# A change to a kernel

A Trainium2 kernel in Tile for eight cores. Each change is traced through the code before it is run; then its result is given, and at the end why.

## The inputs

From the reference program:

~~~python
kernel_name = 'mk_adaln_d1_jaxref_r8_43be52'
~~~

The reference program's inputs, by name, type and shape, before any split over the cores:

~~~text
L0_attn_x: bfloat16 [8, 512, 128]
L0_attn_Wq: bfloat16 [128, 1024]
L0_attn_Wk: bfloat16 [128, 1024]
L0_attn_Wv: bfloat16 [128, 1024]
L0_attn_Wo: bfloat16 [1024, 128]
L0_attn_bo: bfloat16 [128]
L0_ffn_Wqkv: bfloat16 [6, 128, 3072]
L0_ffn_q_scale: bfloat16 [6, 64]
L0_ffn_k_scale: bfloat16 [6, 64]
L0_ffn_Wo: bfloat16 [6, 1024, 128]
L0_ffn_ln_g: bfloat16 [6, 128]
L0_ffn_ln_b: bfloat16 [6, 128]
L0_ffn_W1: bfloat16 [6, 128, 682]
L0_ffn_b1: bfloat16 [6, 682]
L0_ffn_W2: bfloat16 [6, 341, 128]
L0_ffn_b2: bfloat16 [6, 128]
L0_c: bfloat16 [8, 128]
L0_wmod: bfloat16 [128, 768]
~~~

## The kernel

This version passes the check below.

~~~python
import math
import numpy as np
import ml_dtypes
import concourse.bass as bass
from concourse import mybir
BF = mybir.dt.bfloat16
F32 = mybir.dt.float32
I32 = mybir.dt.int32
ALU = mybir.AluOpType
AF = mybir.ActivationFunctionType
PSUM = bass.MemoryType.PSUM
T, C, H, D, W = 512, 128, 16, 64, 32
NB = T // 128
L = 6
HP = 300
HID = 341
CH = [(0, 128), (128, 128), (256, 85)]
EPS = 1e-5
def input_shard_spec():
    b = ("core_a", "core_b", "hbm")
    return {"L0_attn_x": (b, None, None), "L0_c": (b, None)}
def _rope_tables():
    half = np.arange(0, D, 2, dtype=np.float64)
    inv = 1.0 / 10000.0 ** (half / D)
    t = np.arange(T, dtype=np.float64)
    n = 256 if T == 256 else T
    fr = t[:, None] * inv[None, :]
    fr = np.concatenate([fr, fr], -1)
    base = (half + 0.4 * D) / (1.4 * D)
    power = (t - n // 2) / (W // 2)
    sc = base[None, :] ** power[:, None]
    sc = np.concatenate([sc, sc], -1)
    sgn = np.concatenate([-np.ones(D // 2), np.ones(D // 2)])[None, :]
    cos, sin = np.cos(fr), np.sin(fr) * sgn
    tab = np.stack([cos * sc, cos / sc, sin * sc, sin / sc], 1)
    tab = tab.reshape(NB, 128, 4, D).transpose(1, 0, 2, 3)
    return np.ascontiguousarray(tab.reshape(128, NB * 4 * D)).astype(np.float32)
def _const_bf():
    ident = np.eye(128)
    cen = np.eye(128) - 1.0 / 128
    avg = np.full((128, 128), 1.0 / 128)
    ones = np.ones((128, 128))
    sel = np.zeros((128, 2))
    sel[:64, 0] = 1
    sel[64:, 1] = 1
    p = np.arange(128)[:, None] % 64
    c = np.arange(96)[None, :]
    mask = np.tile(np.where((c >= p) & (c <= p + 32), 0.0, -1e30), (1, 4))
    dup = (np.arange(128)[None, :] % 64 == p).astype(float)
    cm = np.where(np.arange(128)[:, None] > np.arange(128)[None, :], -1e30, 0.0)
    m = np.concatenate([ident, cen, avg, ones, sel, dup, mask, cm], 1)
    return m.astype(np.float32).astype(ml_dtypes.bfloat16)
def kernel(tc, ins, outs):
    nc = tc.nc
    V, A, P, PE = nc.vector, nc.scalar, nc.gpsimd, nc.tensor
    cb_d = nc.inline_tensor(_const_bf(), name="cb_const")
    rope_d = nc.inline_tensor(_rope_tables(), name="rope_const")
    with tc.tile_pool(name="persist", bufs=1) as pp:
        cb = pp.tile([128, 128 * 6 + 2 + 384], BF, name="cb")
        ident, cen, avg, ones = (cb[:, 128 * i:128 * i + 128] for i in range(4))
        sel = cb[:, 512:514]
        dup = cb[:, 514:642]
        mask = cb[:, 642:1026]
        cmask = cb[:, 1026:1154]
        xin = pp.tile([128, NB, C], BF, name="xin")
        nc.scalar.dma_start(out=xin[:], in_=ins["L0_attn_x"][0].rearrange("(j p) d -> p j d", p=128))
        crow = pp.tile([1, 128], BF, name="crow")
        nc.sync.dma_start(out=crow[:], in_=ins["L0_c"][:, :])
        nc.sync.dma_start(out=cb[:], in_=cb_d[:, :])
        wmod = pp.tile([128, 768], BF, name="wmod")
        nc.scalar.dma_start(out=wmod[:], in_=ins["L0_wmod"][:, :])
        vec = pp.tile([32, 128], BF, name="vec")
        b1r = pp.tile([6, 2 * HID], BF, name="b1r")
        qsr = pp.tile([1, 2, L * D], BF, name="qsr")
        wo0 = pp.tile([128, 8, 128], BF, name="wo0")
        rope = pp.tile([128, NB, 4, D], F32, name="rope")
        V.memset(vec[:], 0.0)
        nc.gpsimd.dma_start(out=vec[0:6, :], in_=ins["L0_ffn_ln_g"][:, :])
        nc.gpsimd.dma_start(out=vec[6:12, :], in_=ins["L0_ffn_ln_b"][:, :])
        nc.gpsimd.dma_start(out=vec[12:18, :], in_=ins["L0_ffn_b2"][:, :])
        nc.gpsimd.dma_start(out=vec[18:19, :], in_=ins["L0_attn_bo"][:].unsqueeze(0))
        nc.gpsimd.dma_start(out=b1r[:], in_=ins["L0_ffn_b1"][:, :])
        nc.gpsimd.dma_start(out=qsr[:, 0], in_=ins["L0_ffn_q_scale"][:, :].rearrange("l d -> (l d)").unsqueeze(0))
        nc.gpsimd.dma_start(out=qsr[:, 1], in_=ins["L0_ffn_k_scale"][:, :].rearrange("l d -> (l d)").unsqueeze(0))
        wo, w1, w2 = [], [], []
        for l in range(L):
            wo.append(pp.tile([128, 8, 128], BF, name=f"wo{l}"))
            w1.append(pp.tile([128, 2 * HID], BF, name=f"w1{l}"))
            w2.append(pp.tile([128, 3, 128], BF, name=f"w2{l}"))
        def load_layer(l):
            nc.sync.dma_start(out=wo[l][:], in_=ins["L0_ffn_Wo"][l].rearrange("(k p) d -> p k d", p=128))
            nc.sync.dma_start(out=w1[l][:], in_=ins["L0_ffn_W1"][l])
            nc.sync.dma_start(out=w2[l][:, 0:2], in_=ins["L0_ffn_W2"][l][0:256, :].rearrange("(k p) d -> p k d", p=128))
            nc.sync.dma_start(out=w2[l][0:85, 2], in_=ins["L0_ffn_W2"][l][256:341, :])
        y = pp.tile([128, NB, C], BF, name="y")
        epst = pp.tile([128, 2], F32, name="epst")
        V.memset(epst[:, 0:1], EPS)
        V.memset(epst[:, 1:2], 10.0 * math.log(2.0))
        A.preload_act_table_set("natural_log_exp_and_others")
        vcol = pp.tile([128, 32], F32, name="vcol")
        vbf = pp.tile([128, 32], BF, name="vbf")
        b1c = pp.tile([128, L, 6], F32, name="b1c")
        b1p = pp.tile([128, L, 6], F32, name="b1p")
        mod = pp.tile([128, 8], F32, name="mod")
        scb = pp.tile([128, 2, 2, L, D], BF, name="scb")
        sg = pp.tile([128, 8], F32, name="sg")
        sgb = pp.tile([128, 2], BF, name="sgb")
        sgn = pp.tile([128, 2], F32, name="sgn")
        gab = pp.tile([128, 2], F32, name="gab")
        rec_all = pp.tile([128, L + 1, NB, 16], F32, name="rec_all")
        def body(safe, tag):
            with tc.tile_pool(name="ps" + tag, bufs=1, space=PSUM) as ps, \
                 tc.tile_pool(name="res" + tag, bufs=2) as res, \
                 tc.tile_pool(name="wk" + tag, bufs=2) as wk, \
                 tc.tile_pool(name="lay" + tag, bufs=2) as lay, \
                 tc.tile_pool(name="one" + tag, bufs=1) as one:
                def pj():
                    return ps.tile([128, 512], F32, name="pj", tag="pj", bufs=3)
                def tp():
                    return ps.tile([128, 1024], BF, name="tp", tag="ms", bufs=2)
                def sp():
                    return ps.tile([128, 2, 512], F32, name="sp", tag="sp", bufs=1)
                def op():
                    return ps.tile([128, 512], F32, name="op", tag="op", bufs=1)
                def ms():
                    return ps.tile([128, 512], F32, name="ms", tag="ms", bufs=2)
                vbuf, pbuf = [], []
                for i in range(6):
                    t = one.tile([128, 16, 65], BF, name=f"v{i}")
                    P.memset(t[:, :, 64:65], 1.0)
                    vbuf.append(t)
                for i in range(2):
                    pbuf.append(one.tile([128, 16, 256], BF, name=f"pb{i}"))
                def load_nle():
                    return A.preload_act_table_set("natural_log_exp_and_others")
                def layernorm(src_bf):
                    xc = ms()
                    PE.matmul(xc[:, 0:256], lhsT=cen, rhs=src_bf, start=True, stop=True)
                    sq = wk.tile([128, 256], BF, name="lnsq", tag="lnsq")
                    A.activation(sq[:], xc[:, 0:256], AF.Square)
                    PE.matmul(xc[:, 256:512], lhsT=avg, rhs=sq[:], start=True, stop=True)
                    ln = wk.tile([128, 256], F32, name="lnln", tag="lnln")
                    A.activation(ln[:], xc[:, 256:512], AF.Ln, bias=epst[:, 0:1])
                    A.activation(ln[:], ln[:], AF.Exp, scale=-0.5)
                    return xc, ln
                def make_xs(xf, xs, h):
                    a, b = 256 * h, 256 * h + 256
                    V.tensor_copy(xs[0:64, a:b], xf[0:64, a:b])
                    e = min(b, T - 1)
                    V.tensor_copy(xs[64:128, a + 1:e + 1], xf[64:128, a:e])
                def out_T(on, ot, jj):
                    pt = tp()
                    for p in range(8):
                        PE.transpose(pt[:, 128 * p:128 * p + 128], on[:, 128 * p:128 * p + 128], ident)
                    A.copy(ot[:, :, 128 * jj:128 * jj + 128], pt[:].rearrange("p (k t) -> p k t", k=8))
                def normalise(o, rec, on_ap):
                    o4 = o[:, 0:260].rearrange("p (i x) -> p i x", i=4)
                    V.reciprocal(rec, o4[:, :, 64])
                    V.tensor_tensor(on_ap, o4[:, :, 0:64], rec.unsqueeze(2).to_broadcast([128, 4, 64]), ALU.mult)
                S = {}
                wq0 = lay.tile([128, 3, 1024], BF, name="wq0", tag="wqkv")
                for i, nm in ((2, "Wv"), (0, "Wq"), (1, "Wk")):
                    nc.sync.dma_start(out=wq0[:, i], in_=ins["L0_attn_" + nm][:, :])
                if not safe:
                    nc.scalar.dma_start(out=wo0[:], in_=ins["L0_attn_Wo"][:, :].rearrange("(k p) d -> p k d", p=128))
                    nc.sync.dma_start(out=rope[:], in_=rope_d[:, :].rearrange("p (j k d) -> p j k d", j=NB, k=4))
                    for l in range(L):
                        load_layer(l)
                    pc = tp()
                    PE.transpose(pc[:, 0:1], crow[:], ident[0:1, 0:1])
                    V.tensor_scalar(sg[:, 0:1], pc[:, 0:1], -1.0, 87.0, ALU.mult, ALU.min)
                    V.tensor_copy(sg[:, 4:5], pc[:, 0:1])
                    A.activation(sg[:, 1:2], sg[:, 0:1], AF.Exp)
                    V.tensor_scalar(sg[:, 1:2], sg[:, 1:2], 1.0, None, ALU.add)
                    V.reciprocal(sg[:, 2:3], sg[:, 1:2])
                    V.tensor_tensor(sg[:, 3:4], sg[:, 2:3], sg[:, 4:5], ALU.mult)
                    V.tensor_copy(sgb[:, 0:1], sg[:, 3:4])
                    V.tensor_tensor(sgb[:, 1:2], sg[:, 3:4], sgb[:, 0:1], ALU.subtract)
                    pm = ms()
                    for k in range(6):
                        for i in range(2):
                            PE.matmul(pm[:, k:k + 1], lhsT=wmod[:, 128 * k:128 * k + 128], rhs=sgb[:, i:i + 1], start=(i == 0), stop=(i == 1))
                    m3 = mod[:, 0:6].rearrange("p (g k) -> p g k", k=3)
                    pm3 = pm[:, 0:6].rearrange("p (g k) -> p g k", k=3)
                    V.tensor_copy(m3[:, :, 0], pm3[:, :, 0])
                    V.tensor_scalar(m3[:, :, 1], pm3[:, :, 1], 1.0, None, ALU.add)
                    V.tensor_scalar(sgn[:], pm3[:, :, 2], 0.0, 2.0, ALU.is_ge, ALU.mult)
                    V.tensor_scalar(sgn[:], sgn[:], -1.0, None, ALU.add)
                    V.tensor_scalar(gab[:], pm3[:, :, 2], -1.0, 0.25, ALU.mult, ALU.max)
                    V.tensor_tensor(gab[:], pm3[:, :, 2], gab[:], ALU.max)
                    V.tensor_tensor(m3[:, :, 2], sgn[:], gab[:], ALU.mult)
                st = wk.tile([128, NB, 6], F32, name="st", bufs=1)
                mv = wk.tile([128, NB, 2], F32, name="mv", bufs=1)
                for j in range(NB):
                    V.bn_stats(st[:, j], xin[:, j])
                    V.bn_aggr(mv[:, j], st[:, j])
                r0 = wk.tile([128, NB], F32, name="r0", bufs=1)
                A.activation(r0[:], mv[:, :, 1], AF.Ln, bias=epst[:, 0:1])
                A.activation(r0[:], r0[:], AF.Exp, scale=-0.5)
                xn0 = wk.tile([128, NB, C], BF, name="xn0", tag="m1")
                ph = tp()
                for j in range(NB):
                    V.tensor_scalar(xn0[:, j], xin[:, j], mv[:, j, 0:1], r0[:, j:j + 1], ALU.subtract, ALU.mult)
                    PE.transpose(ph[:, 128 * j:128 * j + 128], xn0[:, j], ident)
                hT = wk.tile([128, T], BF, name="hT", tag="m1")
                V.tensor_scalar(hT[:], ph[:, 0:512], mod[:, 1:2], mod[:, 0:1], ALU.mult, ALU.add)
                xT = one.tile([128, T], BF, name="xT")
                qk0 = lay.tile([128, 2, 8, T], BF, name="qk0", tag="qkT")
                x1 = one.tile([128, T], F32, name="x1")
                x1b = one.tile([128, T], BF, name="x1b")
                def proj0(p):
                    for i in range(2):
                        b = pj()
                        PE.matmul(b[:], lhsT=wq0[:, i, 128 * p:128 * p + 128], rhs=hT[:], start=True, stop=True)
                        (A.copy if i else V.tensor_copy)(qk0[:, i, p], b[:])
                def v0(j):
                    for i in range(2):
                        b = pj()
                        PE.matmul(b[:], lhsT=hT[:, 128 * j:128 * j + 128], rhs=wq0[:, 2, 512 * i:512 * i + 512], start=True, stop=True)
                        (A.copy if i else V.tensor_copy)(vbuf[j][:, 8 * i:8 * i + 8, 0:64], b[:].rearrange("p (h d) -> p h d", d=64))
                def pair0(h, p):
                    if p == 0:
                        S["on", h] = wk.tile([128, 2, 1024], BF, name="on0", tag="t1")
                    e = wk.tile([128, 2, 896], BF, name="e0", tag=("t2", "qn")[p % 2])
                    q0 = 256 * h
                    ko = 512 * h
                    groups = [[(0, 0, 256), (1, 256, 256)]] * h + [[(2 * h, 0, 256), (2 * h + 1, 256, 128)]]
                    for gi_, grp in enumerate(groups):
                        diag = gi_ == h
                        if p % 2 == 0:
                            st_ = sp()
                            sb = [st_[:, 0], st_[:, 1]]
                        else:
                            sb = [pj()[:], pj()[:]]
                        n = grp[-1][1] + grp[-1][2]
                        for par in range(2):
                            if diag:
                                for (i, o, w_) in grp:
                                    PE.matmul(sb[par][:, o:o + 128], lhsT=ident, rhs=cmask, start=(o == 0), stop=False, skip_group_check=True)
                        for (i, o, w_) in grp:
                            for par in range(2):
                                r = 64 * par
                                qq = q0 + 256 - w_
                                PE.matmul(sb[par][:, o:o + w_], lhsT=qk0[r:r + 64, 1, p, 128 * i:128 * i + 128],
                                          rhs=qk0[r:r + 64, 0, p, qq:qq + w_], start=not diag, stop=True, skip_group_check=True)
                        eo = 512 * gi_
                        if p % 2 == 0:
                            A.activation(e[:, :, eo:eo + n], st_[:, :, 0:n], AF.Exp, scale=0.125)
                        else:
                            for par in range(2):
                                A.activation(e[:, par, eo:eo + n], sb[par][:, 0:n], AF.Exp, scale=0.125)
                    o = op()
                    for jj in range(2):
                        j = 2 * h + jj
                        for par in range(2):
                            for i in range(j + 1):
                                c = 256 * i + (128 * jj if i <= 2 * h else 0)
                                k = 65 * (2 * jj + par)
                                PE.matmul(o[:, k:k + 65], lhsT=e[:, par, c:c + 128], rhs=vbuf[i][:, 2 * p + par], start=(i == 0), stop=(i == j))
                    o4 = o[:, 0:260].rearrange("p (j a x) -> p j a x", j=2, a=2)
                    rec = rec_all[:, L, 2 * h:2 * h + 2, 2 * p:2 * p + 2]
                    V.reciprocal(rec, o4[:, :, :, 64])
                    V.tensor_tensor(S["on", h][:, :, 128 * p:128 * p + 128].rearrange("p j (a d) -> p j a d", a=2), o4[:, :, :, 0:64],
                                    rec.unsqueeze(3).to_broadcast([128, 2, 2, 64]), ALU.mult)
                    if p == 7:
                        S["ot0"] = wk.tile([128, 8, 256], BF, name="ot0", tag="ot")
                        for jj in range(2):
                            out_T(S["on", h][:, jj], S["ot0"], jj)
                def prep2():
                    pt = tp()
                    PE.transpose(pt[:, 0:32], vec[:], ident[0:32, 0:32])
                    V.tensor_copy(vcol[:], pt[:, 0:32])
                    V.tensor_copy(vbf[:], pt[:, 0:32])
                    pb = tp()
                    for k in range(6):
                        off, n = CH[k % 3]
                        off += HID * (k // 3)
                        PE.transpose(pb[0:n, 8 * k:8 * k + 6], b1r[:, off:off + n], ident[0:6, 0:6])
                    for k in range(6):
                        n = CH[k % 3][1]
                        V.tensor_copy(b1p[0:n, :, k], pb[0:n, 8 * k:8 * k + 6])
                    for i in range(2):
                        pq = pj()
                        PE.matmul(pq[:, 0:L * D], lhsT=ones[0:1, :], rhs=qsr[:, i], start=True, stop=True)
                        A.copy(scb[:, 0, i].rearrange("p l d -> p (l d)"), pq[:, 0:L * D])
                    for s_ in range(2):
                        P.tensor_copy(scb[:, 1, :, :, 32 * s_:32 * s_ + 32], scb[:, 0, :, :, 32 - 32 * s_:64 - 32 * s_])
                def tail0(h):
                    c0 = slice(256 * h, 256 * h + 256)
                    po = ms()
                    for k in range(8):
                        PE.matmul(po[:, 0:256], lhsT=wo0[:, k], rhs=S["ot0"][:, k], start=(k == 0), stop=(k == 7))
                    tmp = wk.tile([128, 256], F32, name="tmp0", tag="f1")
                    V.tensor_scalar(tmp[:], po[:, 0:256], vcol[:, 18:19], mod[:, 2:3], ALU.add, ALU.mult)
                    V.tensor_tensor(x1[:, c0], tmp[:], xT[:, c0], ALU.add)
                    V.tensor_copy(x1b[:, c0], x1[:, c0])
                    if h == 0:
                        S["xf", 0] = res.tile([128, T], F32, name="xf", tag="xf")
                        S["xs", 0] = res.tile([128, T], BF, name="xs", tag="xs")
                        V.memset(S["xs", 0][64:128, 0:1], 0.0)
                    xc, rs = layernorm(x1b[:, c0])
                    t = wk.tile([128, 256], F32, name="lnt", tag="f1")
                    V.tensor_tensor(t[:], xc[:, 0:256], rs[:], ALU.mult)
                    V.tensor_scalar(S["xf", 0][:, c0], t[:], mod[:, 4:5], mod[:, 3:4], ALU.mult, ALU.add)
                    make_xs(S["xf", 0], S["xs", 0], h)
                def setup(l):
                    tab = lay.tile([128, NB, 4, D], BF, name="tab")
                    for k in range(4):
                        P.tensor_tensor(tab[:, :, k], rope[:, :, k],
                                        scb[:, k // 2, k % 2, l].unsqueeze(1).to_broadcast([128, NB, D]), ALU.mult)
                    w = lay.tile([128, 3072], BF, name="wqkv", tag="wqkv")
                    nc.sync.dma_start(out=w[:], in_=ins["L0_ffn_Wqkv"][l])
                    S["tab", l], S["w", l] = tab, w
                    if safe:
                        return
                    pw = pj()
                    for k in range(6):
                        off, n = CH[k % 3]
                        off += HID * (k // 3)
                        PE.matmul(pw[0:n, k:k + 1], lhsT=w1[l][:, off:off + n], rhs=vbf[:, 6 + l:7 + l], start=True, stop=True)
                    for n, ks in ((128, (0, 1)), (128, (3, 4)), (85, (2,)), (85, (5,))):
                        sl = slice(ks[0], ks[-1] + 1)
                        V.tensor_tensor(b1c[0:n, l, sl], pw[0:n, sl], b1p[0:n, l, sl], ALU.add)
                    P.tensor_scalar(w1[l][:], w1[l][:], vcol[:, l:l + 1], 1.0, ALU.mult, ALU.mult)
                def norms(l, j):
                    tk = slice(128 * j, 128 * j + 128)
                    xs, w = S["xs", l], S["w", l]
                    rn = wk.tile([128, 32], F32, name="rn", bufs=3)
                    sqs = []
                    for g in range(4):
                        b = pj()
                        for k in range(4):
                            p = 4 * g + k
                            PE.matmul(b[:, 128 * k:128 * k + 128], lhsT=w[:, 128 * p:128 * p + 128], rhs=xs[:, tk], start=True, stop=True)
                        sq = wk.tile([128, 512], BF, name="sq", bufs=5)
                        A.activation(sq[:], b[:], AF.Square)
                        sqs.append(sq)
                    ss = pj()
                    for p in range(16):
                        PE.matmul(ss[:, 2 * p:2 * p + 2], lhsT=sqs[p // 4][:, 128 * (p % 4):128 * (p % 4) + 128], rhs=sel, start=True, stop=True)
                    lns = wk.tile([128, 32], F32, name="lns")
                    V.tensor_scalar(lns[:], ss[:, 0:32], 1e-24, None, ALU.max)
                    A.activation(lns[:], lns[:], AF.Ln, scale=float(2.0 ** 20))
                    A.activation(rn[:], lns[:], AF.Exp, scale=-0.5, bias=epst[:, 1:2])
                    S["rn", l, j] = rn
                def prep(l, j):
                    xs, w, tab = S["xs", l], S["w", l], S["tab", l]
                    tk = slice(128 * j, 128 * j + 128)
                    if j == 0:
                        S["qkT", l] = lay.tile([128, 16, T], BF, name="qkT", tag="qkT")
                    qkT = S["qkT", l]
                    rn = S["rn", l, j]
                    qn = wk.tile([128, 2048], BF, name="qn")
                    for i in range(4):
                        b = pj()
                        PE.matmul(b[:], lhsT=xs[:, tk], rhs=w[:, 512 * i:512 * i + 512], start=True, stop=True)
                        V.tensor_tensor(qn[:, 512 * i:512 * i + 512].rearrange("p (h d) -> p h d", d=64),
                                        b[:].rearrange("p (h d) -> p h d", d=64),
                                        rn[:, 8 * i:8 * i + 8].unsqueeze(2).to_broadcast([128, 8, 64]), ALU.mult)
                    vt = vbuf[((l + 1) * NB + j) % 6]
                    for i in range(2):
                        b = pj()
                        PE.matmul(b[:], lhsT=xs[:, tk], rhs=w[:, 2048 + 512 * i:2560 + 512 * i], start=True, stop=True)
                        A.copy(vt[:, 8 * i:8 * i + 8, 0:64], b[:].rearrange("p (h d) -> p h d", d=64))
                    t1 = wk.tile([128, 2048], BF, name="t1")
                    t2 = wk.tile([128, 2048], BF, name="t2", tag="t2")
                    for q in range(2):
                        cs = slice(1024 * q, 1024 * q + 1024)
                        qv = qn[:, cs].rearrange("p (h d) -> p h d", h=16)
                        V.tensor_tensor(t1[:, cs].rearrange("p (h d) -> p h d", h=16), qv,
                                        tab[:, j, q].unsqueeze(1).to_broadcast([128, 16, 64]), ALU.mult)
                        t2v = t2[:, cs].rearrange("p (h d) -> p h d", h=16)
                        for s in range(2):
                            V.tensor_tensor(t2v[:, :, 32 * s:32 * s + 32], qv[:, :, 32 - 32 * s:64 - 32 * s],
                                            tab[:, j, 2 + q, 32 * s:32 * s + 32].unsqueeze(1).to_broadcast([128, 16, 32]), ALU.mult)
                        for g in range(2):
                            b = pj()
                            for p in range(4):
                                c = 1024 * q + 512 * g + 128 * p
                                PE.matmul(b[:, 128 * p:128 * p + 128], lhsT=t1[:, c:c + 128], rhs=ident, start=True, stop=False)
                                PE.matmul(b[:, 128 * p:128 * p + 128], lhsT=t2[:, c:c + 128], rhs=ident, start=False, stop=True)
                            A.copy(qkT[:, 8 * q + 4 * g:8 * q + 4 * g + 4, tk], b[:].rearrange("p (k t) -> p k t", k=4))
                def attn(l, j):
                    qkT = S["qkT", l]
                    vt = vbuf[((l + 1) * NB + j) % 6]
                    vp = vbuf[((l + 1) * NB + j - 1) % 6]
                    pb = pbuf[j % 2]
                    on = wk.tile([128, 1024], BF, name="on", tag="on")
                    t0 = 128 * j
                    for g in range(2):
                        s = sp()
                        for par in range(2):
                            r = 64 * par
                            PE.matmul(s[:, par, 0:384], lhsT=dup[r:r + 64], rhs=mask[r:r + 64], start=True, stop=True)
                        for i in range(4):
                            for par in range(2):
                                r = 64 * par
                                p = 4 * g + i
                                o0 = 96 * i
                                qT, kT = qkT[r:r + 64, p], qkT[r:r + 64, 8 + p]
                                kw = dict(start=False, stop=True, skip_group_check=True)
                                PE.matmul(s[0:64, par, o0:o0 + 96], lhsT=kT[:, t0:t0 + 64], rhs=qT[:, t0:t0 + 96], **kw)
                                PE.matmul(s[64:128, par, o0:o0 + 64], lhsT=kT[:, t0 + 64:t0 + 128], rhs=qT[:, t0 + 64:t0 + 128], **kw)
                                if j:
                                    PE.matmul(s[64:128, par, o0 + 64:o0 + 96], lhsT=kT[:, t0 - 64:t0], rhs=qT[:, t0:t0 + 32], **kw)
                        e = wk.tile([128, 8, 96], BF, name="e", bufs=3)
                        A.activation(e[:].rearrange("p (a i) c -> p a (i c)", a=2), s[:, :, 0:384], AF.Exp, scale=8.0)
                        for q in range(2):
                            r = 64 * q
                            (V if q else P).tensor_copy(pb[r:r + 64, 8 * g:8 * g + 8, r:r + 96], e[r:r + 64])
                        for par in range(2):
                            o = op()
                            for i in range(4):
                                PE.matmul(o[:, 65 * i:65 * i + 65], lhsT=pb[:, 8 * g + 4 * par + i, 0:128], rhs=vt[:, 8 * g + 2 * i + par],
                                          start=(i == 0), stop=True, skip_group_check=True)
                            if j:
                                for i in range(4):
                                    PE.matmul(o[:, 65 * i:65 * i + 65], lhsT=pb[:, 8 * g + 4 * par + i, 128:256], rhs=vp[:, 8 * g + 2 * i + par],
                                              start=False, stop=True, skip_group_check=True)
                            normalise(o, rec_all[:, l, j, 8 * g + 4 * par:8 * g + 4 * par + 4],
                                      on[:, 512 * g:512 * g + 512].rearrange("p (i a d) -> p a i d", i=4, a=2)[:, par])
                    if j % 2 == 0:
                        S["ot", l, j // 2] = wk.tile([128, 8, 256], BF, name="ot", tag="ot")
                    out_T(on, S["ot", l, j // 2], j % 2)
                def tail(l, h):
                    with tc.high_priority(offset=HP):
                        tail_(l, h)
                def tail_(l, h):
                    c0 = slice(256 * h, 256 * h + 256)
                    if h == 0:
                        S["xa", l] = res.tile([128, T], F32, name="xa", tag="xa")
                        S["xas", l] = res.tile([128, T], BF, name="xas", tag="xas")
                        V.memset(S["xas", l][64:128, 0:1], 0.0)
                        S["xf", l + 1] = res.tile([128, T], F32, name="xf", tag="xf")
                        if l < L - 1:
                            S["xs", l + 1] = res.tile([128, T], BF, name="xs", tag="xs")
                            V.memset(S["xs", l + 1][64:128, 0:1], 0.0)
                    xa, xas, xf, xn_ = S["xa", l], S["xas", l], S["xf", l], S["xf", l + 1]
                    po = ms()
                    ot = S["ot", l, h]
                    for k in range(8):
                        PE.matmul(po[:, 0:256], lhsT=wo[l][:, k], rhs=ot[:, k], start=(k == 0), stop=(k == 7))
                    V.tensor_tensor(xa[:, c0], po[:, 0:256], xf[:, c0], ALU.add)
                    make_xs(xa, xas, h)
                    xc, rs = layernorm(xas[:, c0])
                    xn = wk.tile([128, 256], BF, name="xn")
                    V.tensor_tensor(xn[:], xc[:, 0:256], rs[:], ALU.mult)
                    gl = wk.tile([128, 3, 256], BF, name="gl")
                    hh = wk.tile([128, 3, 256], BF, name="hh")
                    ga, gb, va = ms(), ms(), pj()
                    gd = [ga[:, 0:256], ga[:, 256:512], gb[:, 0:256]]
                    vd = [va[:, 0:256], va[:, 256:512], gb[:, 256:512]]
                    for k in range(3):
                        off, n = CH[k]
                        gm = PE.matmul(gd[k][0:n], lhsT=w1[l][:, HID + off:HID + off + n], rhs=xn[:], start=True, stop=True)
                    for k in range(3):
                        off, n = CH[k]
                        PE.matmul(vd[k][0:n], lhsT=w1[l][:, off:off + n], rhs=xn[:], start=True, stop=True)
                    for k in range(3):
                        n = CH[k][1]
                        gi = A.activation(gl[0:n, k], gd[k][0:n], AF.Gelu, bias=b1c[0:n, l, 3 + k:4 + k])
                        if k == 0:
                            tc.add_manual_dep(gi.ins, gm.ins.name, mybir.DependencyInfo(mybir.DependencyClass.Sync, mybir.DependencyReason.DATA), reason="gelus together")
                        V.scalar_tensor_tensor(hh[0:n, k], vd[k][0:n], b1c[0:n, l, k:k + 1], gl[0:n, k], ALU.add, ALU.mult)
                    ld = load_nle()
                    tc.add_manual_dep(ld.ins, gi.ins.name, mybir.DependencyInfo(mybir.DependencyClass.NoSync, mybir.DependencyReason.DATA), reason="table")
                    po = ms()
                    for k in range(3):
                        n = CH[k][1]
                        PE.matmul(po[:, 0:256], lhsT=w2[l][0:n, k], rhs=hh[0:n, k], start=(k == 0), stop=(k == 2))
                    V.scalar_tensor_tensor(xn_[:, c0], po[:, 0:256], vcol[:, 12 + l:13 + l], xa[:, c0], ALU.add, ALU.add)
                    if l < L - 1:
                        make_xs(xn_, S["xs", l + 1], h)
                v0(0)
                v0(1)
                for p in range(8):
                    proj0(p)
                    pair0(0, p)
                if not safe:
                    prep2()
                setup(0)
                for t in pbuf:
                    P.memset(t[:], 0.0)
                px = tp()
                for j in range(NB):
                    PE.transpose(px[:, 128 * j:128 * j + 128], xin[:, j], ident)
                A.copy(xT[:], px[:, 0:512])
                tail0(0)
                v0(2)
                v0(3)
                pair0(1, 0)
                norms(0, 0)
                for p in range(1, 4):
                    pair0(1, p)
                prep(0, 0)
                for p in range(4, 8):
                    pair0(1, p)
                norms(0, 1)
                for l in range(L):
                    prep(l, 1)
                    if l == 0:
                        tail0(1)
                    else:
                        tail(l - 1, 1)
                    attn(l, 0)
                    norms(l, 2)
                    attn(l, 1)
                    prep(l, 2)
                    norms(l, 3)
                    tail(l, 0)
                    if l < L - 1:
                        setup(l + 1)
                    prep(l, 3)
                    if l < L - 1:
                        norms(l + 1, 0)
                    attn(l, 2)
                    if l < L - 1:
                        prep(l + 1, 0)
                        norms(l + 1, 1)
                    attn(l, 3)
                tail(L - 1, 1)
                yT = wk.tile([128, T], BF, name="yT", tag="m1")
                V.scalar_tensor_tensor(yT[:], S["xf", L][:], mod[:, 5:6], x1[:], ALU.mult, ALU.add)
                pt = tp()
                yv = yT[:].rearrange("c (p j) -> c j p", j=NB)
                for j in range(NB):
                    PE.transpose(pt[:, 128 * j:128 * j + 128], yv[:, j], ident)
                V.tensor_copy(y[:].rearrange("p j d -> p (j d)"), pt[:, 0:512])
        body(False, "a")
        every = pp.tile([128, 8, NB * C], BF, name="every")
        with tc.collective(replica_groups=[list(range(8))], shared_outs=[every[:]], sems=1) as cc:
            (recv,) = cc.sems
            cc.remote_dma_broadcast_einops(every[:], y[:].rearrange("p j d -> p (j d)"), remote_sem=recv, repeat="R p f -> S p R f")
            cc.wait_inc(recv, 16, acquire=[every[:]])
        nc.sync.dma_start(out=outs[0][:, :, :].rearrange("r (p j) d -> p r (j d)", j=NB), in_=every[:])
~~~

## The check

Each version is built for the chip and then run in the instruction-level simulator with its race detector on. The run must end, and the outputs must be finite and agree with the reference within bounds. A version can fail by a data race, a semaphore race, a deadlock, NaN or inf, wrong values, a read of memory that it has not written, or a refusal by the build. The simulator fills memory that was never written with NaN and refuses most reads of bytes that still belong to an earlier tile. Tile gives a tile its slot at its first write; tiles of one tag take their slots in the order in which the code first writes them, while other ready work may be reordered; a deadlock over slots is found when the kernel is built.

## Change 1, to the kernel above

~~~diff
--- before.py
+++ after.py
@@ -13,6 +13,7 @@
 NB = T // 128
 L = 6
 HP = 300
+LO = 1e-30
 HID = 341
 CH = [(0, 128), (128, 128), (256, 85)]
 EPS = 1e-5
@@ -48,7 +49,9 @@
     mask = np.tile(np.where((c >= p) & (c <= p + 32), 0.0, -1e30), (1, 4))
     dup = (np.arange(128)[None, :] % 64 == p).astype(float)
     cm = np.where(np.arange(128)[:, None] > np.arange(128)[None, :], -1e30, 0.0)
-    m = np.concatenate([ident, cen, avg, ones, sel, dup, mask, cm], 1)
+    qi, ci = np.arange(128)[:, None], np.arange(256)[None, :]
+    nm = np.where((ci >= qi + 96) & (ci <= qi + 128), 0.0, -1e30)
+    m = np.concatenate([ident, cen, avg, ones, sel, dup, mask, cm, cm.T, nm], 1)
     return m.astype(np.float32).astype(ml_dtypes.bfloat16)
 def kernel(tc, ins, outs):
     nc = tc.nc
@@ -56,12 +59,14 @@
     cb_d = nc.inline_tensor(_const_bf(), name="cb_const")
     rope_d = nc.inline_tensor(_rope_tables(), name="rope_const")
     with tc.tile_pool(name="persist", bufs=1) as pp:
-        cb = pp.tile([128, 128 * 6 + 2 + 384], BF, name="cb")
+        cb = pp.tile([128, 128 * 9 + 2 + 384], BF, name="cb")
         ident, cen, avg, ones = (cb[:, 128 * i:128 * i + 128] for i in range(4))
         sel = cb[:, 512:514]
         dup = cb[:, 514:642]
         mask = cb[:, 642:1026]
         cmask = cb[:, 1026:1154]
+        cmask_n = cb[:, 1154:1282]
+        nmask = cb[:, 1282:1538]
         xin = pp.tile([128, NB, C], BF, name="xin")
         nc.scalar.dma_start(out=xin[:], in_=ins["L0_attn_x"][0].rearrange("(j p) d -> p j d", p=128))
         crow = pp.tile([1, 128], BF, name="crow")
@@ -157,6 +162,20 @@
                     o4 = o[:, 0:260].rearrange("p (i x) -> p i x", i=4)
                     V.reciprocal(rec, o4[:, :, 64])
                     V.tensor_tensor(on_ap, o4[:, :, 0:64], rec.unsqueeze(2).to_broadcast([128, 4, 64]), ALU.mult)
+                def safe_softmax(q_ap, k_ap, n, mask_ap, scale, dsts):
+                    s = ms()
+                    mw = mask_ap.shape[1]
+                    PE.matmul(s[:, 0:n], lhsT=q_ap, rhs=k_ap, start=True, stop=False, skip_group_check=True)
+                    PE.matmul(s[:, n - mw:n], lhsT=ident, rhs=mask_ap, start=False, stop=True, skip_group_check=True)
+                    m = wk.tile([128, 2], F32, name="smax")
+                    V.tensor_reduce(m[:, 0:1], s[:, 0:n], mybir.AxisListType.X, ALU.max)
+                    V.tensor_scalar(m[:, 1:2], m[:, 0:1], -scale, None, ALU.mult)
+                    pn = wk.tile([128, 512], BF, name="pn", tag="sq", bufs=5)
+                    A.activation(pn[:, 0:n], s[:, 0:n], AF.Exp, bias=m[:, 1:2], scale=scale)
+                    pt = tp()
+                    for i, d in enumerate(dsts):
+                        PE.transpose(pt[:, 128 * i:128 * i + 128], pn[:, 128 * i:128 * i + 128], ident)
+                        V.tensor_copy(d, pt[:, 128 * i:128 * i + 128])
                 S = {}
                 wq0 = lay.tile([128, 3, 1024], BF, name="wq0", tag="wqkv")
                 for i, nm in ((2, "Wv"), (0, "Wq"), (1, "Wk")):
@@ -224,31 +243,39 @@
                     e = wk.tile([128, 2, 896], BF, name="e0", tag=("t2", "qn")[p % 2])
                     q0 = 256 * h
                     ko = 512 * h
-                    groups = [[(0, 0, 256), (1, 256, 256)]] * h + [[(2 * h, 0, 256), (2 * h + 1, 256, 128)]]
-                    for gi_, grp in enumerate(groups):
-                        diag = gi_ == h
-                        if p % 2 == 0:
-                            st_ = sp()
-                            sb = [st_[:, 0], st_[:, 1]]
-                        else:
-                            sb = [pj()[:], pj()[:]]
-                        n = grp[-1][1] + grp[-1][2]
+                    if safe:
                         for par in range(2):
-                            if diag:
-                                for (i, o, w_) in grp:
-                                    PE.matmul(sb[par][:, o:o + 128], lhsT=ident, rhs=cmask, start=(o == 0), stop=False, skip_group_check=True)
-                        for (i, o, w_) in grp:
+                            r = 64 * par
+                            for jj in range(2):
+                                j = 2 * h + jj
+                                safe_softmax(qk0[r:r + 64, 0, p, 128 * j:128 * j + 128], qk0[r:r + 64, 1, p, 0:128 * j + 128], 128 * j + 128, cmask_n, 0.125,
+                                             [e[:, par, 256 * i + (128 * jj if i <= 2 * h else 0):][:, 0:128] for i in range(j + 1)])
+                    else:
+                        groups = [[(0, 0, 256), (1, 256, 256)]] * h + [[(2 * h, 0, 256), (2 * h + 1, 256, 128)]]
+                        for gi_, grp in enumerate(groups):
+                            diag = gi_ == h
+                            if p % 2 == 0:
+                                st_ = sp()
+                                sb = [st_[:, 0], st_[:, 1]]
+                            else:
+                                sb = [pj()[:], pj()[:]]
+                            n = grp[-1][1] + grp[-1][2]
                             for par in range(2):
-                                r = 64 * par
-                                qq = q0 + 256 - w_
-                                PE.matmul(sb[par][:, o:o + w_], lhsT=qk0[r:r + 64, 1, p, 128 * i:128 * i + 128],
-                                          rhs=qk0[r:r + 64, 0, p, qq:qq + w_], start=not diag, stop=True, skip_group_check=True)
-                        eo = 512 * gi_
-                        if p % 2 == 0:
-                            A.activation(e[:, :, eo:eo + n], st_[:, :, 0:n], AF.Exp, scale=0.125)
-                        else:
-                            for par in range(2):
-                                A.activation(e[:, par, eo:eo + n], sb[par][:, 0:n], AF.Exp, scale=0.125)
+                                if diag:
+                                    for (i, o, w_) in grp:
+                                        PE.matmul(sb[par][:, o:o + 128], lhsT=ident, rhs=cmask, start=(o == 0), stop=False, skip_group_check=True)
+                            for (i, o, w_) in grp:
+                                for par in range(2):
+                                    r = 64 * par
+                                    qq = q0 + 256 - w_
+                                    PE.matmul(sb[par][:, o:o + w_], lhsT=qk0[r:r + 64, 1, p, 128 * i:128 * i + 128],
+                                              rhs=qk0[r:r + 64, 0, p, qq:qq + w_], start=not diag, stop=True, skip_group_check=True)
+                            eo = 512 * gi_
+                            if p % 2 == 0:
+                                A.activation(e[:, :, eo:eo + n], st_[:, :, 0:n], AF.Exp, scale=0.125)
+                            else:
+                                for par in range(2):
+                                    A.activation(e[:, par, eo:eo + n], sb[par][:, 0:n], AF.Exp, scale=0.125)
                     o = op()
                     for jj in range(2):
                         j = 2 * h + jj
@@ -388,26 +415,37 @@
                     on = wk.tile([128, 1024], BF, name="on", tag="on")
                     t0 = 128 * j
                     for g in range(2):
-                        s = sp()
-                        for par in range(2):
-                            r = 64 * par
-                            PE.matmul(s[:, par, 0:384], lhsT=dup[r:r + 64], rhs=mask[r:r + 64], start=True, stop=True)
-                        for i in range(4):
+                        if safe:
+                            for i in range(4):
+                                for par in range(2):
+                                    r = 64 * par
+                                    p = 4 * g + i
+                                    c = 8 * g + 4 * par + i
+                                    k0 = t0 - 128 if j else 0
+                                    safe_softmax(qkT[r:r + 64, p, t0:t0 + 128], qkT[r:r + 64, 8 + p, k0:t0 + 128], t0 + 128 - k0,
+                                                 nmask if j else nmask[:, 128:256], 8.0,
+                                                 [pb[:, c, 128:256], pb[:, c, 0:128]] if j else [pb[:, c, 0:128]])
+                        else:
+                            s = sp()
                             for par in range(2):
                                 r = 64 * par
-                                p = 4 * g + i
-                                o0 = 96 * i
-                                qT, kT = qkT[r:r + 64, p], qkT[r:r + 64, 8 + p]
-                                kw = dict(start=False, stop=True, skip_group_check=True)
-                                PE.matmul(s[0:64, par, o0:o0 + 96], lhsT=kT[:, t0:t0 + 64], rhs=qT[:, t0:t0 + 96], **kw)
-                                PE.matmul(s[64:128, par, o0:o0 + 64], lhsT=kT[:, t0 + 64:t0 + 128], rhs=qT[:, t0 + 64:t0 + 128], **kw)
-                                if j:
-                                    PE.matmul(s[64:128, par, o0 + 64:o0 + 96], lhsT=kT[:, t0 - 64:t0], rhs=qT[:, t0:t0 + 32], **kw)
-                        e = wk.tile([128, 8, 96], BF, name="e", bufs=3)
-                        A.activation(e[:].rearrange("p (a i) c -> p a (i c)", a=2), s[:, :, 0:384], AF.Exp, scale=8.0)
-                        for q in range(2):
-                            r = 64 * q
-                            (V if q else P).tensor_copy(pb[r:r + 64, 8 * g:8 * g + 8, r:r + 96], e[r:r + 64])
+                                PE.matmul(s[:, par, 0:384], lhsT=dup[r:r + 64], rhs=mask[r:r + 64], start=True, stop=True)
+                            for i in range(4):
+                                for par in range(2):
+                                    r = 64 * par
+                                    p = 4 * g + i
+                                    o0 = 96 * i
+                                    qT, kT = qkT[r:r + 64, p], qkT[r:r + 64, 8 + p]
+                                    kw = dict(start=False, stop=True, skip_group_check=True)
+                                    PE.matmul(s[0:64, par, o0:o0 + 96], lhsT=kT[:, t0:t0 + 64], rhs=qT[:, t0:t0 + 96], **kw)
+                                    PE.matmul(s[64:128, par, o0:o0 + 64], lhsT=kT[:, t0 + 64:t0 + 128], rhs=qT[:, t0 + 64:t0 + 128], **kw)
+                                    if j:
+                                        PE.matmul(s[64:128, par, o0 + 64:o0 + 96], lhsT=kT[:, t0 - 64:t0], rhs=qT[:, t0:t0 + 32], **kw)
+                            e = wk.tile([128, 8, 96], BF, name="e", bufs=3)
+                            A.activation(e[:].rearrange("p (a i) c -> p a (i c)", a=2), s[:, :, 0:384], AF.Exp, scale=8.0)
+                            for q in range(2):
+                                r = 64 * q
+                                (V if q else P).tensor_copy(pb[r:r + 64, 8 * g:8 * g + 8, r:r + 96], e[r:r + 64])
                         for par in range(2):
                             o = op()
                             for i in range(4):
@@ -527,6 +565,23 @@
                     PE.transpose(pt[:, 128 * j:128 * j + 128], yv[:, j], ident)
                 V.tensor_copy(y[:].rearrange("p j d -> p (j d)"), pt[:, 0:512])
         body(False, "a")
+        with tc.tile_pool(name="chk_ps", bufs=1, space=PSUM) as ps, tc.tile_pool(name="chk", bufs=1) as sb:
+            NR = (L + 1) * NB * 16
+            ra = rec_all[:].rearrange("p l j h -> p (l j h)")
+            ok = sb.tile([128, NR], F32, name="ok")
+            okr = sb.tile([128, 1], F32, name="okr")
+            okb = sb.tile([128, 1], BF, name="okb")
+            V.tensor_scalar(ok[:], ra, LO, None, ALU.is_ge)
+            V.scalar_tensor_tensor(ok[:], ra, 1e30, ok[:], ALU.is_le, ALU.mult)
+            V.tensor_reduce(okr[:], ok[:], mybir.AxisListType.X, ALU.min)
+            V.tensor_copy(okb[:], okr[:])
+            pk = ps.tile([1, 1], F32, name="pk")
+            PE.matmul(pk[:], lhsT=okb[:], rhs=ones[:, 0:1], start=True, stop=True)
+            oki = sb.tile([1, 1], I32, name="oki")
+            V.tensor_copy(oki[:], pk[:])
+            good = nc.values_load(oki[:], min_val=0, max_val=128)
+        with tc.If(good < 128):
+            body(True, "b")
         every = pp.tile([128, 8, NB * C], BF, name="every")
         with tc.collective(replica_groups=[list(range(8))], shared_outs=[every[:]], sems=1) as cc:
             (recv,) = cc.sems
~~~

### Trace

1. Hunks in diff order.
 - `LO = 1e-30` is added.
 - `_const_bf` appends `cm.T` (128 columns) and `nm` (256).
 - `cb` grows from 1154 to 1538 columns, with views `cmask_n` and `nmask`.
 - `safe_softmax` is new. It uses PSUM tag `ms` twice (`s`, and `pt` through `tp()`), SBUF tag `sq`, and new tag `smax`.
 - `pair0` and `attn` gain `if safe:` branches; the old code moves under `else`.
 - After `body(False, "a")` come pools `chk_ps` and `chk`, a range test over `rec_all`, `values_load`, and `with tc.If(good < 128): body(True, "b")`.

2. Constants. The old width is 512+2+128+384+128 = 1154, which equals 128*6+2+384. The new width is 1154+128+256 = 1538, which equals 128*9+2+384. `cmask_n` takes 1154:1282 and `nmask` 1282:1538. The DMA to `cb` fills the whole tile. Closed.

3. Does SBUF still fit? The total is near 208 KiB = 212992, so add bytes with 32-byte padding.
 - persist: cb 3104, xin 1024, crow 256, wmod 1536, vec 256, b1r 1376, qsr 1536, rope 4096, six wo 12288, w1 8256, w2 4608, y 1024, small tiles 608, scb 3072, rec_all 1792, every 8192. The sum is about 53.0 KB, plus 2048 if the attention `wo0` has its own slot: at most about 55170.
 - one: 12480+16384+4096 = 32960. lay: 12288+32768+4096 = 49152. res: 12288. wk: about 61730.
 - The total is at most about 211300, below the roughly 208 KiB the Trainium skill's SBUF page gives as usable. Body b lacks `e` (4608) and adds only `smax`. Closed by the sum.

4. Is PSUM free for `pk`? Body a uses pj 3, ms 2, sp 2, op 1 = 8 banks, and its pool closes before `chk_ps` opens. `chk_ps` closes before body b. Closed.

5. Is all of `rec_all` written? `pair0` writes `[:, L, 2*h:2*h+2, 2*p:2*p+2]` for h 0..1 and p 0..7: all 4×16. `normalise` writes 4 at `8*g+4*par` for l 0..5, j 0..3: 0, 4, 8, 12. All 448 are written before the check reads them.

6. Check operands. `okb` [128,1] against `ones[:, 0:1]` gives [1,1] in fp32, and 128 ones sum to 128 exactly. VectorE reads PSUM and writes int32 in SBUF. `scalar_tensor_tensor` in place computes (ra<=1e30)*ok. NaN compares false and gives 0. Legal.

7. `safe_softmax` shapes. In `pair0`, n is 128, 256, 384, 512; the last is one full bank. `lhsT` and `rhs` share start partition 0 or 64. The mask covers the last 128 columns. For h=1, j=3 the destinations are 128, 384, 640, 768, ending at 896, the width of `e`. In `attn`, j=0 uses n=128 and `nmask[:, 128:256]`; j≥1 uses n=256 with previous keys to `pb[:, c, 128:256]`. First key index for row q is q+96 of 256, a 32-token look-back, matching the old mask. Accumulation: start clears the bank, the mask matmul adds on set bits. Closed.

8. Could tag `ms` or `sq` deadlock in body b? Each call writes `s`, then `pt`; with two slots, next `s` waits for the Exp read and next `pt` for the copies. No caller holds an `ms` tile across a call. `pn` is released after its transposes, and the four `sqs` of `norms` finish inside that function before any later `pn`. These close.

9. Which persistent tiles does body b read after body a? Skipped under `safe`: loads of `wo0`, `rope`, the layers, modulation, `prep2`, and the W1 scaling (`if safe: return`). So b depends on bytes left by a. `rope`, `scb`, each `w1[l]`, `b1c`, `vcol`, `mod` each have one tile. `tail0` in b reads `lhsT=wo0[:, k]`; who holds that slot by then?

10. Names in pool `persist` (bufs=1): `wo0 = pp.tile([128, 8, 128], BF, name="wo0")`, and at l=0, `wo.append(pp.tile([128, 8, 128], BF, name=f"wo{l}"))`, also name "wo0". Neither gives a tag. Is the default tag the name? `t = one.tile(..., name=f"v{i}")` makes six tiles through one variable `t` in a bufs=1 pool, all live together, so the variable cannot be the tag; it must be the name. Then both "wo0" tiles share one tag and one slot.

11. Why did that work before the change? First writes run in code order: the `wo0` DMA, then `load_layer(0)` writing `wo[0]`. The latter waits until `wo0` is released, after its last reader, `tail0(1)` in body a. `tail(0, 0)`, the first reader of `wo[0]`, comes later in code. So one slot serves both in turn.

12. With the change, `wo0` gains readers in body b: `tail0(0)` and `tail0(1)` inside the If. Its release depends on all accessors, so it now falls after the If. The first write of `wo[0]` in body a waits for that release. `tail(0, 0)` in body a needs `wo[0]`; layers 0 to 5 follow; `rec_all` and `good` need them; the If needs `good`; and the release needs the If. The chain closes on itself. Whether the branch would be taken at run time is irrelevant, since the cycle is over slots at build.

13. Remaining: `y` is overwritten inside the If and read by the broadcast afterwards, ordered by tile dependencies. The ACT table is reloaded by `load_nle` in each tail. Nothing fails earlier.

14. Weighing: space, masks, shapes and the range check hold. The one finding is the shared "wo0" slot, whose first tile now lives until after the If while its second tile is needed before it. It is certain on every schedule if the default tag is the name, as step 10 indicates; the remaining doubt is only that rule. The forecast is a slot deadlock found at build.

Verdict before the run: it deadlocks (chance of passing: 25 in 100).

### Result

The version deadlocked.

~~~text
concourse.bass_interp.DeadlockException: Deadlock detected!
Tile xs_2584 (needed by I-2585, InstMemset from kernel.py::475) is waiting for a slot of tag 'xs' (without tag= or offset=, a tile's tag is its name) of pool 'resa' (bufs=2); all of that tag's slots are held by xs_1558, xs_586.
Tile xas_3607 (needed by I-3608, InstMemset from kernel.py::471) is waiting for a slot of tag 'xas' (without tag= or offset=, a tile's tag is its name) of pool 'resa' (bufs=2); all of that tag's slots are held by xas_1555, xas_2581.
Tile wo0_118 (needed by I-187, InstDMACopy from kernel.py::96) is waiting for a slot of tag 'wo0' (without tag= or offset=, a tile's tag is its name) of pool 'persist' (bufs=1); all of that tag's slots are held by wo0_108.
Tile tab_2633 (needed by I-2634, InstTensorTensor from kernel.py::336) is waiting for a slot of tag 'tab' (without tag= or offset=, a tile's tag is its name) of pool 'laya' (bufs=2); all of that tag's slots are held by tab_1607, tab_545.
Tile wqkv_2638 (needed by I-2639, InstDMACopy from kernel.py::339) is waiting for a slot of tag 'wqkv' (without tag= or offset=, a tile's tag is its name) of pool 'laya' (bufs=2); all of that tag's slots are held by wqkv_1612, wqkv_550.
Tile sp_2033 (needed by I-2034, InstMatmult from kernel.py::432) is waiting for a slot of tag 'sp' (without tag= or offset=, a tile's tag is its name) of pool 'psa' (bufs=1); all of that tag's slots are held by sp_1980.
If the tiles on a line above must be live at the same time, raise bufs= for their tag or give some of them another tag.
Core 0, ins I-1561, InstMatmult from kernel.py::480 deadlocked waiting for instruction I-187, InstDMACopy from kernel.py::96 to complete in instruction I-1561
Core 0, ins I-1562, InstMatmult from kernel.py::480 deadlocked waiting for instruction I-187, InstDMACopy from kernel.py::96 to complete in instruction I-1562
[cut]
~~~

## Trying a fix

Steps 10 to 12 already found this fault. The message confirms the naming rule: wo0_118, first written by I-187, waits for the one slot of tag 'wo0' in pool 'persist', held by wo0_108. I-1561 and I-1562 wait for I-187. The two tiles need separate tags.

~~~diff
--- before.py
+++ after.py
@@ -78,5 +78,5 @@
         b1r = pp.tile([6, 2 * HID], BF, name="b1r")
         qsr = pp.tile([1, 2, L * D], BF, name="qsr")
-        wo0 = pp.tile([128, 8, 128], BF, name="wo0")
+        wo0 = pp.tile([128, 8, 128], BF, name="wo_attn")
         rope = pp.tile([128, NB, 4, D], F32, name="rope")
         V.memset(vec[:], 0.0)
~~~

The new name is used nowhere else in 'persist', so both weights can live through the If and I-187 no longer waits for body b. The second slot adds 2048 bytes per partition. The recount is 55072 + 32960 + 49152 + 12288 + 61728 = 211200, below about 208 KiB. The other waiting tags should drain once layer 0 proceeds. The remaining risk is a fault inside the large If or in loading `good`, which the deadlock hid. Chance of passing: 84 in 100.

The patched version passed the check.

The pass confirms that a separate slot ends the deadlock and that the build fits in SBUF; the patched version was not run on a chip. It cures the fault, adds no wait, keeps the whole change and gives up one slot of 2048 bytes per partition. The forecast's "55072" is 96 bytes short, as is the 608 of step 3: the `persist` sum is 55168, which makes the total 211296, still below about 208 KiB. Nothing printed shows whether the check entered `body(True, "b")`.

## Why change 1 failed

The rule that decides the case comes from the message: without `tag=` or `offset=`, a tile's tag is its name, and the tiles of one tag in one pool share its slots, here one because of `bufs=1`. Before the change, `tail0(1)` of the only body was the last reader of the first tile. The slot therefore passed to the layer-0 load before `tail(0, 0)` read it.

On a chip. The build stops while the instructions are being ordered, so no program exists and nothing reaches a chip.

The trace in hindsight. The forecast of a slot deadlock was right. Step 12 decided it, on the slot sharing found in steps 10 and 11. Step 10 inferred the name-as-tag rule from `name=f"v{i}"`; the message states it, which settles the doubt left open in step 14.

Step 3 has a false item: "small tiles 608". The ten small tiles, `epst` 32, `vcol` 128, `vbf` 64, `b1c` 160, `b1p` 160 and five of 32, make 704. The `persist` sum is 53120, and with 2048 it is 55168, so the step's "about 55170" and its total of about 211300 stand. The patched version holds both weights in their own slots and passed, so the fit is now confirmed by the build.

To carry over. When a change makes a later block read a persistent tile again, check whether a later tile of the same tag, which is its name unless the code gives another, has to wait for that tile's slot. Then check whether that later tile is needed before the new block can run. With `bufs=1` for the tag, any two tiles of that tag in one pool share the slot.
